# A change to a kernel

A Trainium2 kernel in raw Bass. Each change is traced through the code before it is run; then its result is given, and at the end why.

## The inputs

From the reference program:

~~~python
kernel_name = 'mk_xattn_ffn_d2_seqx_r2_b8a53c'
~~~

The reference program's inputs, by name, type and shape:

~~~text
x: float32 [16, 100, 512]
ctx_1024: float32 [16, 722, 512]
L0_xattn_Wq: float32 [1024, 512]
L0_xattn_bq: float32 [1024]
L0_xattn_Wk: float32 [1024, 512]
L0_xattn_bk: float32 [1024]
L0_xattn_Wv: float32 [1024, 512]
L0_xattn_bv: float32 [1024]
L0_xattn_Wo: float32 [512, 1024]
L0_xattn_bo: float32 [512]
L0_ffn_Wg: float32 [512, 8]
L0_ffn_W1: float32 [8, 512, 2048]
L0_ffn_b1: float32 [8, 2048]
L0_ffn_W2: float32 [8, 2048, 512]
L0_ffn_b2: float32 [8, 512]
L1_xattn_Wq: float32 [512, 512]
L1_xattn_bq: float32 [512]
L1_xattn_Wkv: float32 [512, 1024]
L1_xattn_bkv: float32 [1024]
L1_xattn_Wproj: float32 [512, 512]
L1_xattn_bproj: float32 [512]
L1_ffn_Wr: float32 [512, 8]
L1_ffn_br: float32 [8]
L1_ffn_W1: float32 [8, 512, 512]
L1_ffn_b1: float32 [8, 512]
L1_ffn_W2: float32 [8, 512, 512]
L1_ffn_b2: float32 [8, 512]
~~~

## The kernel

This version passes the check below. Parts that the changes do not touch are left out, as marked.

~~~python
from contextlib import ExitStack
import concourse.bass as bass
from concourse import mybir
import numpy as np
F32 = mybir.dt.float32
F32R = mybir.dt.float32r
F16 = mybir.dt.float16
BF16 = mybir.dt.bfloat16
I32 = mybir.dt.int32
U32 = mybir.dt.uint32
ALU = mybir.AluOpType
ACT = mybir.ActivationFunctionType
AX_X = mybir.AxisListType.X
P = 128
NB = 16
NQ = 100
NT = NB * NQ
NK = 722
D = 512
# ... lines 20 to 28 left out
E = 8
REP = P // E
EPS = 1e-5
SLOT_MAX = 200
ROWS = NT + SLOT_MAX
TABLE_W = D + E
# ... lines 35 to 42 left out
        last = nc.tensor.matmul(out, w, m, start=(first and n == 0), stop=(final and n == len(todo) - 1))
    return last
class Chain:
    def __init__(self, eng, sem, start=0):
        self.eng, self.sem, self.start, self.n = eng, sem, start, 0
# ... lines 48 to 52 left out
    def link(self, ins):
        self.step(ins)
        self.wait()
def wait_first(eng, sem, value, passed):
    eng.wait_ge(sem, value)
    eng.sem_inc(passed, 1)
class Stage:
# ... lines 60 to 67 left out
    def sb(self, name, shape, dt):
        return self.ctx.enter_context(self.nc.sbuf_tensor(f"{self.tag}_{name}", shape, dt))
    def ps(self, name, shape, dt=F32):
        return self.ctx.enter_context(self.nc.psum_tensor(f"{self.tag}_{name}", shape, dt))
    def sem(self, name):
        self.sems.append(self.nc.alloc_semaphore(f"{self.tag}_{name}"))
        return self.sems[-1]
# ... lines 75 to 94 left out
        st = Stage(nc, ctx, "setup")
# ... lines 96 to 105 left out
def query_stage(nc, tag, ident, x_rows, wq_t, bq_cols, scale, queries, shared, ctx_t, ctx_parts, split_here, first_pass):
# ... lines 107 to 116 left out
    with ExitStack() as ctx:
        st = Stage(nc, ctx, tag)
# ... lines 119 to 131 left out
        xp = [st.ps(f"xp{i}", [P, DC, P]) for i in range(4)]
# ... lines 133 to 143 left out
        with nc.Block() as block:
# ... lines 145 to 248 left out
            def _(act):
# ... lines 250 to 274 left out
                for g in range(NG):
                    for t in range(T):
# ... lines 277 to 282 left out
                        nc.scalar.activation(q_val[:, t % 2], qp[n % 4][:], ACT.Identity, bias=bias_s[:, t:t + 1],
                                             scale=scale).then_inc(q_val_done, 1)
# ... lines 285 to 333 left out
        for bank in sorted(range(banks), key=lambda i: ended.index(users[i][-1]) if users[i] else i - banks):
# ... lines 335 to 341 left out
def attention_pass(nc, tag, ident, HP, shared, ctx_t, ctx_parts, split_here, passes, bk_cols, bv_cols, queries, attended, wo_t):
# ... lines 343 to 375 left out
    with ExitStack() as ctx:
        st = Stage(nc, ctx, tag)
# ... lines 378 to 387 left out
        HALF = P // 2
# ... lines 389 to 420 left out
        passed = st.sem("passed")
# ... lines 422 to 488 left out
        def slots(b, par, last, engine):
# ... lines 490 to 512 left out
        with nc.Block() as block:
# ... lines 514 to 688 left out
            def _(act):
# ... lines 690 to 705 left out
                def program(b, par, last, half_b):
                    for s in slots(b, par, last, "act"):
# ... lines 708 to 741 left out
                        elif s[0] == "values":
# ... lines 743 to 745 left out
                            to, of = slice(at * HALF, (at + 1) * HALF), slice((1 - at) * HALF, (2 - at) * HALF)
# ... lines 747 to 751 left out
            def _(dve):
# ... lines 753 to 783 left out
                def program(b, par, last, half_b):
                    for s in slots(b, par, last, "dve"):
# ... lines 786 to 815 left out
                        elif s[0] == "values":
# ... lines 817 to 824 left out
                            nc.vector.tensor_tensor(pv_rest[rows], lo, pv_rest[rows], ALU.add).then_inc(lo_added, 1)
# ... lines 826 to 834 left out
def output_stage(nc, tag, ident, x_rows, weights, T, bo, attended, wg, bg_cols, acc, table, logits_t, logits, gated, keep, ahead_w, w1, w2):
    x_all, xn, zero, gate, gates, stored = keep
    CG = 4
    NG = NB // CG
    with ExitStack() as ctx:
        st = Stage(nc, ctx, tag)
        ln = layernorm_buffers(st)
        stats, moments, veps, std, rstd, _ = ln
# ... lines 843 to 851 left out
        passed = st.sem("passed")
        with ExitStack() as inner:
# ... lines 854 to 864 left out
            with nc.Block() as block:
# ... lines 866 to 884 left out
                def _(pool):
                    wait_first(pool, b_in, 16, passed)
                    for b in range(0, NB, 2):
                        if b % X_PART == 0:
                            wait_first(pool, x_in[b // X_PART], 16, passed)
                        nc.gpsimd.tensor_tensor(x_all[:, b:b + 2], x_all[:, b:b + 2],
                                                bo_all[:, :].unsqueeze(1).broadcast_to([NQ, 2, D]), ALU.add).then_inc(x_biased, 1)
                    wait_first(pool, g_in, 32, passed)
                    nc.gpsimd.tensor_copy(g_hi[:], g_raw[:]).then_inc(g_hi_done, 1)
                    pool.wait_ge(g_hi_done, 1)
                    nc.gpsimd.tensor_tensor(g_lo[:], g_raw[:], f32(g_hi[:]), ALU.subtract).then_inc(g_lo_done, 1)
                    pool.wait_ge(g_lo_done, 1)
                @block.scalar
                def _(act):
                    for b in range(NB):
# ... lines 900 to 902 left out
                        nc.scalar.activation(o_hi[:, par], o_raw[:, par], ACT.Copy).then_inc(o_hi_done, 1)
                @block.vector
                def _(dve):
                    nc.vector.memset(zero[:], 0.0)
                    def split(b, par):
                        dve.wait_ge(o_hi_done, b + 1)
                        nc.vector.tensor_tensor(o_lo[:, par], o_raw[:, par], f32(o_hi[:, par]),
                                                ALU.subtract).then_inc(o_lo_done, 1)
                    def add(i, par):
                        dve.wait_ge(y_done[par], i + 1)
                        cur = x_all[:, i * 2 + par]
                        nc.vector.tensor_tensor(cur, yp[par][0:NQ, :], cur, ALU.add).then_inc(y_read[par], 1)
# ... lines 915 to 938 left out
        with ExitStack() as inner:
# ... lines 940 to 942 left out
            xp = [it.ps(f"xp{i}", [P, DC, P]) for i in range(4)]
# ... lines 944 to 953 left out
            with nc.Block() as block:
                @block.sync
                def _(sp):
                    rows = lambda t, w: t[0:NT, w].rearrange("(b p) d -> p b d", p=NQ)
                    sp.dma_start(rows(acc, slice(0, D)), x_all[:]).then_inc(stored, 16)
                    w1_raw, w2_raw, _, w_early = ahead_w
                    for q in range(1 if gated else 2):
                        e, part = divmod(q, w1.shape[2] // TW)
                        cols = slice(part * TW, (part + 1) * TW)
                        sp.dma_start(w1_raw[:, q], w1[e, :, cols].rearrange("(c p) n -> p c n", p=P)).then_inc(w_early[q], 16)
                        sp.dma_start(w2_raw[:, q], w2[e, cols, :].rearrange("(c p) n -> p c n", p=P)).then_inc(w_early[q], 16)
                    for r in range(SLOT_MAX // NQ):
                        at = slice(NT + r * NQ, NT + (r + 1) * NQ)
                        sp.dma_start(acc[at, :], zero[:, 0:D]).then_inc(stored, 16)
                        sp.dma_start(table[at, :], zero[:]).then_inc(stored, 16)
                    sp.wait_ge(rows_ready, 1)
                    sp.dma_start(rows(table, slice(0, D)), xn[:]).then_inc(stored, 16)
                @block.vector
                def _(dve):
                    chain = Chain(dve, step)
                    layernorm_scales(nc, dve, chain, ln, var_ready, std_ready)
                    def split_low(b):
                        dve.wait_ge(xt_hi_done, b + 1)
                        cols = slice(b * NQ, (b + 1) * NQ)
                        nc.vector.tensor_tensor(xt_lo[:, :, cols], xp[b % 4][:, :, 0:NQ], f32(xt_hi[:, :, cols]),
                                                ALU.subtract).then_inc(xt_lo_done, 1)
                    def copy_logits(g):
                        dve.wait_ge(l_done, g + 1)
                        nc.vector.tensor_scalar(logits_t[:, g * CG * NQ:(g + 1) * CG * NQ], lp[g % 2][:], bg[:, 0:1], None,
                                                ALU.add).then_inc(l_copied, 1)
                    for b in range(NB):
                        nc.vector.tensor_scalar(xn[:, b, :], x_all[:, b, :], moments[:, b, 0:1], rstd[:, b:b + 1],
                                                ALU.subtract, ALU.mult).then_inc(xn_ready, 1)
# ... lines 987 to 996 left out
                    nc.vector.tensor_copy(logits[:], tp[0:NQ]).then_inc(lt_copied, 1)
                    if gated:
                        dve.wait_ge(lt_copied, 1)
                        chain.link(nc.vector.tensor_reduce(top[:], logits[:], AX_X, ALU.max))
                        nc.vector.tensor_tensor(soft[:], logits[:], top[:, :].unsqueeze(2).broadcast_to([NQ, NB, E]),
                                                ALU.subtract).then_inc(shifted, 1)
# ... lines 1003 to 1005 left out
                        nc.vector.tensor_copy(gates[:], gate[:, :].unsqueeze(2).broadcast_to([NQ, NB, E])).then_inc(gates_ready, 1)
                        dve.wait_ge(gates_ready, 1)
                @block.scalar
                def _(act):
                    act.wait_ge(var_ready, 1)
                    nc.scalar.activation(std[:], veps[:], ACT.Sqrt).then_inc(std_ready, 1)
                    for b in range(NB):
                        act.wait_ge(xt_done, b + 1)
                        nc.scalar.activation(xt_hi[:, :, b * NQ:(b + 1) * NQ], xp[b % 4][:, :, 0:NQ],
                                             ACT.Copy).then_inc(xt_hi_done, 1)
# ... lines 1016 to 1018 left out
                    else:
                        act.wait_ge(lt_copied, 1)
                        nc.scalar.activation(gates[:], logits[:], ACT.Sigmoid).then_inc(gates_ready, 1)
                        act.wait_ge(gates_ready, 1)
                @block.tensor
                def _(pe):
# ... lines 1025 to 1031 left out
                    for b in range(NB):
# ... lines 1033 to 1035 left out
                        for c in range(DC):
                            last = nc.tensor.transpose(xp[b % 4][:, c, 0:NQ], xn[:, b, c * P:(c + 1) * P],
                                                       ident[0:NQ, 0:NQ])
                        last.then_inc(xt_done, 1)
                        if b % CG == CG - 2 and b > CG:
                            router(b // CG - 1)
                    router(NG - 1)
                    pe.wait_ge(l_copied, NG)
# ... lines 1044 to 1053 stand in the diff
        tri = st.sb("tri", [NQ, NQ], BF16)
        ones = st.sb("ones", [NQ, NQ], BF16)
        slot_id = st.sb("slot_id", [NQ, NQ], F16)
        token = st.sb("token", [NQ, NB, 2], F16)
        dummy = st.sb("dummy", [NQ, NS], F32)
# ... lines 1059 to 1061 left out
        hundred = st.sb("hundred", [NQ, NB, E], F32)
        unit = st.sb("unit", [NQ, NB, E], F32)
        hot = st.sb("hot", [NQ, 2, NB, NQ], F16)
# ... lines 1065 to 1075 stand in the diff
            same = st.sb("same", [P, P], BF16)
            lane = st.sb("lane", [P, 1], I32)
            lane_f = st.sb("lane_f", [P, 1], F32)
# ... lines 1079 to 1106 left out
        def search(dve, chain):
# ... lines 1108 to 1128 left out
            for j in range(8):
# ... lines 1130 to 1135 left out
                nc.vector.tensor_scalar(enough[:], cnt[:], float(slots), None, ALU.is_ge).then_inc(enough_ready, 1)
# ... lines 1137 to 1153 left out
            nc.vector.tensor_tensor(eq[:], logits[:], value, ALU.is_equal).then_inc(eq_ready, 1)
# ... lines 1155 to 1158 left out
            nc.vector.tensor_tensor(chosen[:], tmp[:], gt[:], ALU.add).then_inc(chosen_ready, 1)
        with nc.Block() as block:
            @block.sync
            def _(sp):
                rows = lambda w: table[0:NT, w].rearrange("(b p) d -> p b d", p=NQ)
                with nc.allow_non_contiguous_dma(reason="eight gates at the end of each row"):
                    sp.dma_start(rows(slice(D, TABLE_W)), gates[:]).then_inc(stored, 16)
                if gated:
                    e, part = divmod(1, w1.shape[2] // TW)
# ... lines 1168 to 1174 stand in the diff
                for raw, high in ((w1_raw, even[0]), (w2_raw, even[2])):
                    for c in range(DC):
                        nc.scalar.activation(high[:, c], raw[:, 0, c], ACT.Copy)
            @block.gpsimd
            def _(pool):
# ... lines 1180 to 1189 left out
                nc.gpsimd.iota(dummy[:], pattern=[[NQ, NS]], base=NT, channel_multiplier=1,
                               allow_small_or_imprecise_dtypes=True).then_inc(consts, 1)
                if choose == "tokens":
                    nc.gpsimd.iota(diff[:], pattern=[[-1, P]], base=P, channel_multiplier=1).then_inc(consts, 1)
                    nc.gpsimd.iota(lane[:], pattern=[[0, 1]], base=0, channel_multiplier=1).then_inc(consts, 1)
# ... lines 1195 to 1200 stand in the diff
                chain = Chain(dve, step)
                dve.wait_ge(consts, NCONST)
                if choose == "tokens":
                    search(dve, chain)
                else:
                    chain.link(nc.vector.tensor_reduce(top[:], logits[:], AX_X, ALU.max))
# ... lines 1207 to 1222 left out
                chain.link(nc.vector.scalar_tensor_tensor(out=unit[:], in0=hundred[:], scalar=float(-NQ), in1=place[:],
                                                          op0=ALU.mult, op1=ALU.add))
                for s in range(NS):
                    ins = nc.vector.tensor_scalar(marks[:, :, :, s, 1], hundred[:], float(s), None, ALU.is_equal)
                chain.link(ins)
                number = token[:, :, 0:1].broadcast_to([NQ, NB, E])
# ... lines 1229 to 1247 stand in the diff
                if choose == "tokens":
                    for j in range(8):
                        pe.wait_ge(enough_ready, j + 1)
# ... lines 1251 to 1254 left out
                    running_count(pe, eq, counted)
                pe.wait_ge(chosen_ready, 1)
                running_count(pe, chosen, counted)
# ... lines 1258 to 1267 stand in the diff
    NQD = FF // (FQ * P)
    FT = FQ * NQD
    XR = 4
    TURN_AT = 1
    with ExitStack() as ctx:
        st = Stage(nc, ctx, tag)
        w1_raw, w2_raw, even, w_early = ahead_w
        w1_hi, w1_lo = (even[0], st.sb("w1_hi", [P, DC, FQ * P], F32R)), (even[1], st.sb("w1_lo", [P, DC, FQ * P], F32R))
        w2_hi, w2_lo = (even[2], st.sb("w2_hi", [P, FQ, D], F32R)), (even[3], st.sb("w2_lo", [P, FQ, D], F32R))
        b1 = st.sb("b1", [P, E * FT], F32)
# ... lines 1278 to 1284 stand in the diff
        h_hi = st.sb("h_hi", [P, 2, slots], F32R)
        h_lo = st.sb("h_lo", [P, 2, slots], F32R)
        y_val = st.sb("y_val", [NQ, NS, D], F32)
        yp = [st.ps(f"yp{s}", [P, D]) for s in range(NS)]
        hp = [st.ps(f"hp{i}", [P, slots]) for i in range(2)]
        xp = [st.ps(f"xp{i}", [P, DC, P]) for i in range(2)]
# ... lines 1291 to 1294 left out
        rows_set, gathered = st.sem("rows_set"), [[st.sem(f"gathered{i}_{s}") for s in range(NS)] for i in range(XR)]
        x_gated = st.sem("x_gated")
# ... lines 1297 to 1299 left out
        scattered, passed = st.sem("scattered"), st.sem("passed")
        def experts(program):
            for e in range(E):
# ... lines 1303 to 1308 stand in the diff
                def load(i, u):
                    e, q, par = i * 2 + u // NQD, u % NQD, u % 2
                    cols = slice(q * FQ * P, (q + 1) * FQ * P)
                    sp.dma_start(w1_raw[:, par], w1[bass.ds(e, 1), :, cols].rearrange("o (c p) n -> p (o c) n", p=P)
                                 ).then_inc(w_in[par], 16)
                    sp.dma_start(w2_raw[:, par], w2[bass.ds(e, 1), cols, :].rearrange("o (c p) n -> p (o c) n", p=P)
                                 ).then_inc(w_in[par], 16)
                sp.dma_start(b1[:], b1_cols).then_inc(b_in, 16)
                def program(e, ep, i, last):
                    for q in range(NQD):
# ... lines 1319 to 1325 stand in the diff
                            load(i, u + 2)
                        if q == 0:
                            sp.wait_ge(y_biased, (i * 2) * NS)
                            sp.dma_start(b2_all[:, ep], b2[bass.ds(e, 1), :].rearrange("o d -> (o d)").partition_broadcast(NQ)
                                         ).then_inc(b2_in[ep], 16)
                experts(program)
            @block.gpsimd
            def _(pool):
# ... lines 1334 to 1349 stand in the diff
                    wait_first(pool, rows_to_set, e + 1, passed)
                    for s in range(NS):
                        wait_first(pool, y_ready, e * NS + s + 1, passed)
                        nc.gpsimd.indirect_dma_start(
                            out=acc, out_offset=bass.IndirectOffsetOnAxis(ap=rows_to[:, ep, s:s + 1], axis=0),
                            in_=y_val[:, s], in_offset=None, compute_op=ALU.add).then_inc(scattered, 16)
                experts(program)
                wait_first(pool, scattered, E * (16 * NS), passed)
# ... lines 1358 to 1368 stand in the diff
                        nc.scalar.activation(xe_hi[:, par, :, s * NQ:(s + 1) * NQ], xp[s % 2][:, :, 0:NQ],
                                             ACT.Copy).then_inc(x_hi, 1)
                def w_high(par, uses, c):
# ... lines 1372 to 1375 left out
                    nc.scalar.activation(w1_hi[par][:, c], w1_raw[:, par, c], ACT.Copy).then_inc(w1_hi_d, 1)
                    nc.scalar.activation(w2_hi[par][:, c], w2_raw[:, par, c], ACT.Copy).then_inc(w2_hi_d, 1)
# ... lines 1378 to 1380 left out
                def program(e, ep, i, last):
                    for q in range(NQD):
                        u = ep * NQD + q
                        for f in range(FQ):
                            m = (e * NQD + q) * FQ + f
                            act.wait_ge(h_done, m + 1)
                            nc.scalar.activation(h_val[:, f % 2], hp[f % 2][:], act_func,
                                                 bias=b1[:, bass.ds(m, 1)]).then_inc(h_val_d, 1)
                            nc.scalar.activation(h_hi[:, f % 2], hp[f % 2][:], act_func,
                                                 bias=b1[:, bass.ds(m, 1)]).then_inc(h_hi_d, 1)
# ... lines 1391 to 1398 left out
            def _(dve):
                def x_low(e, par):
                    for s in range(NS):
                        dve.wait_ge(x_hi, e * NS + s + 1)
                        cols = slice(s * NQ, (s + 1) * NQ)
                        nc.vector.tensor_tensor(xe_lo[:, par, :, cols], xp[s % 2][:, :, 0:NQ], f32(xe_hi[:, par, :, cols]),
                                                ALU.subtract).then_inc(x_lo, 1)
                def w_low(n, par, c):
                    if n > 0:
                        dve.wait_ge(w1_hi_d, (n - 1) * FQ + c + 1)
                    nc.vector.tensor_tensor(w1_lo[par][:, c], w1_raw[:, par, c], f32(w1_hi[par][:, c]),
                                            ALU.subtract).then_inc(w1_lo_d, 1)
                    if n > 0:
                        dve.wait_ge(w2_hi_d, (n - 1) * FQ + c + 1)
                    nc.vector.tensor_tensor(w2_lo[par][:, c], w2_raw[:, par, c], f32(w2_hi[par][:, c]),
                                            ALU.subtract).then_inc(w2_lo_d, 1)
# ... lines 1415 to 1417 left out
                def program(e, ep, i, last):
                    for q in range(NQD):
                        for f in range(FQ):
# ... lines 1421 to 1423 left out
                            nc.vector.tensor_tensor(h_lo[:, f % 2], h_val[:, f % 2], f32(h_hi[:, f % 2]),
                                                    ALU.subtract).then_inc(h_lo_d, 1)
# ... lines 1426 to 1431 left out
                    for s in range(NS):
                        dve.wait_ge(y_done, e * NS + s + 1)
# ... lines 1434 to 1440 stand in the diff
            def _(pe):
                def turn(e):
                    par = e % XR
                    for s in range(NS):
# ... lines 1445 to 1451 stand in the diff
                def program(e, ep, i, last):
                    def second(q, f):
# ... lines 1454 to 1470 left out
                    for q in range(NQD):
                        par = (ep * NQD + q) % 2
                        pe.wait_ge(w1_lo_d, (e * NQD + q + 1) * FQ)
                        for f in range(FQ):
# ... lines 1475 to 1480 left out
                            if before is not None:
                                second(*before)
# ... lines 1483 to 1489 stand in the diff
    NQD = FF // (FQ * P)
    FT = FQ * NQD
    with ExitStack() as ctx:
        st = Stage(nc, ctx, tag)
        w1_raw, w2_raw, even, w_early = ahead_w
        w1_hi, w1_lo = (even[0], st.sb("w1_hi", [P, DC, FQ * P], F32R)), (even[1], st.sb("w1_lo", [P, DC, FQ * P], F32R))
        w2_hi, w2_lo = (even[2], st.sb("w2_hi", [P, FQ, D], F32R)), (even[3], st.sb("w2_lo", [P, FQ, D], F32R))
        b1 = st.sb("b1", [P, E * FT], F32)
# ... lines 1498 to 1504 stand in the diff
        h_hi = st.sb("h_hi", [P, 2, slots], F32R)
        h_lo = st.sb("h_lo", [P, 2, slots], F32R)
        y_cols = st.sb("y_cols", [P, DC, slots], F32)
        y_val = st.sb("y_val", [NQ, NS, D], F32)
        yp = [st.ps(f"yp{c}", [P, slots]) for c in range(DC)]
        hp = [st.ps(f"hp{i}", [P, slots]) for i in range(2)]
        xp = [st.ps(f"xp{i}", [P, DC, P]) for i in range(2)]
# ... lines 1512 to 1515 left out
        rows_set, gathered = st.sem("rows_set"), [[st.sem(f"gathered{i}_{s}") for s in range(NS)] for i in range(2)]
# ... lines 1517 to 1519 left out
        scattered, passed = st.sem("scattered"), st.sem("passed")
        def experts(program):
            for e in range(E):
                program(e, e % 2, e // 2, e >= E - 2)
        def ahead(ep, last):
# ... lines 1525 to 1530 stand in the diff
                def load(i, u):
                    e, q, par = i * 2 + u // NQD, u % NQD, u % 2
                    cols = slice(q * FQ * P, (q + 1) * FQ * P)
                    sp.dma_start(w1_raw[:, par], w1[bass.ds(e, 1), :, cols].rearrange("o (c p) n -> p (o c) n", p=P)
                                 ).then_inc(w_in[par], 16)
                    sp.dma_start(w2_raw[:, par], w2[bass.ds(e, 1), cols, :].rearrange("o (c p) n -> p (o c) n", p=P)
                                 ).then_inc(w_in[par], 16)
                sp.dma_start(b1[:], b1_cols).then_inc(b_in, 16)
                sp.dma_start(b2[:], b2_cols).then_inc(b_in, 16)
                def program(e, ep, i, last):
                    for q in range(NQD):
# ... lines 1542 to 1548 stand in the diff
                            load(i, u + 2)
                experts(program)
            @block.gpsimd
# ... lines 1552 to 1561 stand in the diff
                    nc.gpsimd.tensor_copy(rows_to[:, par], slot_rows[:, bass.ds(e * NS, NS)]).then_inc(rows_to_set, 1)
                    wait_first(pool, rows_to_set, e + 1, passed)
                    for s in range(NS):
                        wait_first(pool, y_ready, e * NS + s + 1, passed)
# ... lines 1566 to 1572 stand in the diff
                        scatter(e - 1, 1 - ep)
                    if ahead(ep, last):
                        gather(e + 1, 1 - ep)
                experts(program)
                wait_first(pool, scattered, (E - 1) * (16 * NS), passed)
                scatter(E - 1, 1)
                wait_first(pool, scattered, E * (16 * NS), passed)
            @block.scalar
            def _(act):
                def x_high(e, par):
                    for s in range(NS):
                        act.wait_ge(x_turned, e * NS + s + 1)
                        nc.scalar.activation(xe_hi[:, par, :, s * NQ:(s + 1) * NQ], xp[s % 2][:, :, 0:NQ],
                                             ACT.Copy).then_inc(x_hi, 1)
                def w_high(par, uses, c):
# ... lines 1588 to 1591 left out
                    nc.scalar.activation(w1_hi[par][:, c], w1_raw[:, par, c], ACT.Copy).then_inc(w1_hi_d, 1)
                    nc.scalar.activation(w2_hi[par][:, c], w2_raw[:, par, c], ACT.Copy).then_inc(w2_hi_d, 1)
                def y_bias(e):
                    act.wait_ge(y_turned, e * NS)
                    for c in range(DC):
                        act.wait_ge(y_done, e * DC + c + 1)
                        nc.scalar.activation(y_cols[:, c], yp[c][:], ACT.Identity,
                                             bias=b2[:, bass.ds(e * DC + c, 1)]).then_inc(y_biased, 1)
                x_high(0, 0)
                act.wait_ge(b_in, 32)
                def program(e, ep, i, last):
                    for q in range(NQD):
                        u = ep * NQD + q
                        for f in range(FQ):
                            m = (e * NQD + q) * FQ + f
                            act.wait_ge(h_done, m + 1)
                            nc.scalar.activation(h_val[:, f % 2], hp[f % 2][:], act_func,
                                                 bias=b1[:, bass.ds(m, 1)]).then_inc(h_val_d, 1)
                            nc.scalar.activation(h_hi[:, f % 2], hp[f % 2][:], act_func,
                                                 bias=b1[:, bass.ds(m, 1)]).then_inc(h_hi_d, 1)
# ... lines 1612 to 1618 left out
            def _(dve):
                def x_low(e, par):
                    for s in range(NS):
                        dve.wait_ge(x_hi, e * NS + s + 1)
                        cols = slice(s * NQ, (s + 1) * NQ)
                        nc.vector.tensor_tensor(xe_lo[:, par, :, cols], xp[s % 2][:, :, 0:NQ], f32(xe_hi[:, par, :, cols]),
                                                ALU.subtract).then_inc(x_lo, 1)
                def w_low(n, par, c):
                    if n > 0:
                        dve.wait_ge(w1_hi_d, (n - 1) * FQ + c + 1)
                    nc.vector.tensor_tensor(w1_lo[par][:, c], w1_raw[:, par, c], f32(w1_hi[par][:, c]),
                                            ALU.subtract).then_inc(w1_lo_d, 1)
                    if n > 0:
                        dve.wait_ge(w2_hi_d, (n - 1) * FQ + c + 1)
                    nc.vector.tensor_tensor(w2_lo[par][:, c], w2_raw[:, par, c], f32(w2_hi[par][:, c]),
                                            ALU.subtract).then_inc(w2_lo_d, 1)
                def y_gate(e, par):
# ... lines 1636 to 1642 stand in the diff
                    w_low(0, 0, c)
                x_low(0, 0)
                def program(e, ep, i, last):
                    for q in range(NQD):
                        for f in range(FQ):
# ... lines 1648 to 1650 left out
                            nc.vector.tensor_tensor(h_lo[:, f % 2], h_val[:, f % 2], f32(h_hi[:, f % 2]),
                                                    ALU.subtract).then_inc(h_lo_d, 1)
# ... lines 1653 to 1661 left out
            def _(pe):
                def turn_back(e):
                    for s in range(NS):
                        pe.wait_ge(y_biased, e * DC + DC)
                        if s >= 2:
                            pe.wait_ge(y_ready, e * NS + s - 1)
                        for c in range(DC):
                            last = nc.tensor.transpose(xp[s % 2][0:NQ, c], y_cols[:, c, s * NQ:(s + 1) * NQ], ident[:])
# ... lines 1670 to 1681 stand in the diff
                def program(e, ep, i, last):
                    def second(q, f):
                        m = (e * NQD + q) * FQ + f
# ... lines 1685 to 1718 left out
def two_layers_kernel(nc, a, out):
    scratch = lambda name, shape, dt=F32: nc.dram_tensor(name, shape, dt).ap()
    with ExitStack() as ctx:
        ident = ctx.enter_context(nc.sbuf_tensor("ident", [P, P], F32))
# ... lines 1723 to 1730 left out
        for layer in layers:
# ... lines 1732 to 1738 left out
            acc = layer["acc"] = out if n == 1 else scratch(f"acc{n}", (ROWS, D))
            table = scratch(f"table{n}", (ROWS, TABLE_W))
            hd = layer["inner"] // layer["heads"]
            with ExitStack() as early:
# ... lines 1743 to 1750 left out
                attention_pass(nc, f"a{n}", ident, HP, shared, a["ctx_t"], parts, n == 0, passes, g("bk"), g("bv"),
                               queries, attended, g("wo"))
            with ExitStack() as mid:
                even = [weights[:, i].rearrange("p (c n) -> p c n", c=DC) for i in range(4)]
# ... lines 1755 to 1760 stand in the diff
                    keep = (hold.sb("x", [NQ, NB, D], F32), hold.sb("xn", [NQ, NB, D], F32),
                            hold.sb("zero", [NQ, TABLE_W], F32), hold.sb("gate", [NQ, NB], F32),
                            hold.sb("gates", [NQ, NB, E], F32), hold.sem("stored"))
                    logits_t = short.enter_context(nc.sbuf_tensor(f"logits_t{n}", [P, NT], F32))
                    logits = short.enter_context(nc.sbuf_tensor(f"logits{n}", [NQ, NB, E], F32))
# ... lines 1766 to 1775 stand in the diff
    from concourse.bass_utils import run_bass_kernel_spmd as _run
    i = {k: np.asarray(v) for k, v in inputs.items()}
# ... lines 1778 to 1806 left out
~~~

## The check

Each version is built for the chip and then run in the instruction-level simulator with its race detector on. The run must end, and the outputs must be finite and agree with the reference within bounds. A version can fail by a data race, a semaphore race, a deadlock, NaN or inf, wrong values, a read of memory that it has not written, or a refusal by the build. The simulator fills memory that was never written with NaN and refuses most reads of bytes that still belong to an earlier tile. The race detector takes semaphore waits and drains, with what follows from them, as order. Queue order serves between TensorE's matmuls and transposes, except in the row-tile case below; on another engine it does not order a compute instruction's write after an earlier compute instruction's read, whatever the distance. It also counts as data races, when nothing orders them, two engines on one PSUM bank and 32-partition quadrant, reads included; two matmuls from different row tiles of one tiling mode into one bank and quadrant; and two Pool instructions in which different Q7 cores both read or both write the same 16 partitions, the cores being counted from each operand's start partition. A wait on an engine's compute instruction covers its earlier compute instructions. Most reads of SBUF or PSUM bytes last written under another tensor's name are refused, padding included.

## Change 1, to the kernel above

~~~diff
--- before.py
+++ after.py
@@ -1044,10 +1044,11 @@
                     for b in range(NB):
                         last = nc.tensor.transpose(tp[0:NQ, b], logits_t[0:E, b * NQ:(b + 1) * NQ], ident[0:E, 0:E])
                     last.then_inc(lt_done, 1)
-def route_stage(nc, tag, ident, logits_t, logits, choose, slots, capacity, slot_rows, table, gated, keep, ahead_w, w1, w2):
+def route_stage(nc, tag, ident, logits_t, logits, choose, slots, capacity, slot_rows, table, gated, keep, ahead_w, w1, w2, first_x):
     x_all, xn, zero, gate, gates, stored = keep
     w1_raw, w2_raw, even, w_early = ahead_w
     NS = slots // NQ
+    x_first, x_first_in, rows_first = first_x
     EXP_ONES = 0x7F800000
     with ExitStack() as ctx:
         st = Stage(nc, ctx, tag)
@@ -1065,11 +1066,14 @@
         marks = st.sb("marks", [NQ, NB, E, NS, 2], F16)
         count_ps = st.ps("count_ps", [P, NB, E])
         rows_ps = st.ps("rows_ps", [P, E * NS, 2])
+        rows0_ps = st.ps("rows0_ps", [P, NS, 2])
         tmp = st.sb("tmp", [NQ, NB, E], F32)
         tmp2 = st.sb("tmp2", [NQ, E, NS], F32)
         tmp3 = st.sb("tmp3", [NQ, E, NS], F32)
+        STORED = 16 * (3 + 2 * (SLOT_MAX // NQ))
         step, counted, chosen_ready = st.sem("step"), st.sem("counted"), st.sem("chosen_ready")
         hot_ready, hot_used = st.sem("hot_ready"), st.sem("hot_used")
+        first_ready, passed = st.sem("first_ready"), st.sem("passed")
         consts, zero_made = st.sem("consts"), st.sem("zero_made")
         if choose == "tokens":
             diff = st.sb("diff", [P, P], I32)
@@ -1168,7 +1172,7 @@
                     cols = slice(part * TW, (part + 1) * TW)
                     sp.dma_start(w1_raw[:, 1], w1[e, :, cols].rearrange("(c p) n -> p c n", p=P)).then_inc(w_early[1], 16)
                     sp.dma_start(w2_raw[:, 1], w2[e, cols, :].rearrange("(c p) n -> p c n", p=P)).then_inc(w_early[1], 16)
-                sp.wait_ge(stored, 16 * (3 + 2 * (SLOT_MAX // NQ)))
+                sp.wait_ge(stored, STORED)
             @block.scalar
             def _(act):
                 act.wait_ge(w_early[0], 32)
@@ -1195,6 +1199,13 @@
                 else:
                     nc.gpsimd.iota(rank[:], pattern=[[0, NB], [-1, E]], base=E, channel_multiplier=0,
                                    allow_small_or_imprecise_dtypes=True).then_inc(consts, 1)
+                wait_first(pool, first_ready, 1, passed)
+                wait_first(pool, stored, STORED, passed)
+                for s in range(NS):
+                    nc.gpsimd.indirect_dma_start(
+                        out=x_first[:, s], out_offset=None, in_=table,
+                        in_offset=bass.IndirectOffsetOnAxis(ap=rows_first[:, s:s + 1], axis=0)
+                    ).then_inc(x_first_in[s], 16)
             NCONST = 8 if choose == "tokens" else 7
             @block.vector
             def _(dve):
@@ -1229,19 +1240,25 @@
                 for s in range(NS):
                     ins = nc.vector.tensor_tensor(marks[:, :, :, s, 0], marks[:, :, :, s, 1], number, ALU.mult)
                 chain.link(ins)
+                ps = rows_ps[0:NQ].rearrange("p (e s) c -> p e s c", e=E)
                 for e in range(E):
                     if e >= 2:
                         dve.wait_ge(hot_used, e - 1)
+                    if e == 2:
+                        chain.link(nc.vector.tensor_tensor(tmp2[:, 0], rows0_ps[0:NQ, :, 1], dummy[:], ALU.mult))
+                        chain.link(nc.vector.tensor_tensor(tmp3[:, 0], dummy[:], tmp2[:, 0], ALU.subtract))
+                        chain.link(nc.vector.tensor_tensor(tmp2[:, 0], rows0_ps[0:NQ, :, 0], tmp3[:, 0], ALU.add))
+                        chain.link(nc.vector.tensor_copy(slot_rows[:, 0:NS], tmp2[:, 0]))
+                        chain.link(nc.vector.tensor_copy(slot_rows[:, E * NS:(E + 1) * NS], tmp2[:, 0]))
+                        nc.vector.tensor_copy(rows_first[:], tmp2[:, 0]).then_inc(first_ready, 1)
                     nc.vector.tensor_tensor(hot[:, e % 2], slot_id[:, :].unsqueeze(1).broadcast_to([NQ, NB, NQ]),
                                             unit[:, :, e:e + 1].broadcast_to([NQ, NB, NQ]), ALU.is_equal).then_inc(hot_ready, 1)
                 dve.wait_ge(hot_used, E)
-                ps = rows_ps[0:NQ].rearrange("p (e s) c -> p e s c", e=E)
-                dm = dummy[:, :].unsqueeze(1).broadcast_to([NQ, E, NS])
-                chain.link(nc.vector.tensor_tensor(tmp2[:], ps[:, :, :, 1], dm, ALU.mult))
-                chain.link(nc.vector.tensor_tensor(tmp3[:], dm, tmp2[:], ALU.subtract))
-                chain.link(nc.vector.tensor_tensor(tmp2[:], ps[:, :, :, 0], tmp3[:], ALU.add))
-                chain.link(nc.vector.tensor_copy(slot_rows[:, 0:E * NS].rearrange("p (e s) -> p e s", e=E), tmp2[:]))
-                chain.link(nc.vector.tensor_copy(slot_rows[:, E * NS:(E + 1) * NS], tmp2[:, 0, :]))
+                dm = dummy[:, :].unsqueeze(1).broadcast_to([NQ, E - 1, NS])
+                chain.link(nc.vector.tensor_tensor(tmp2[:, 1:E], ps[:, 1:E, :, 1], dm, ALU.mult))
+                chain.link(nc.vector.tensor_tensor(tmp3[:, 1:E], dm, tmp2[:, 1:E], ALU.subtract))
+                chain.link(nc.vector.tensor_tensor(tmp2[:, 1:E], ps[:, 1:E, :, 0], tmp3[:, 1:E], ALU.add))
+                chain.link(nc.vector.tensor_copy(slot_rows[:, NS:E * NS].rearrange("p (e s) -> p e s", e=E - 1), tmp2[:, 1:E]))
             @block.tensor
             def _(pe):
                 pe.wait_ge(consts, NCONST)
@@ -1258,10 +1275,11 @@
                 for e in range(E):
                     pe.wait_ge(hot_ready, e + 1)
                     for b in range(NB):
-                        last = nc.tensor.matmul(rows_ps[0:NQ, e * NS:(e + 1) * NS, :], hot[:, e % 2, b], marks[:, b, e],
+                        to = rows_ps[0:NQ, e * NS:(e + 1) * NS, :] if e else rows0_ps[0:NQ]
+                        last = nc.tensor.matmul(to, hot[:, e % 2, b], marks[:, b, e],
                                                 start=(b == 0), stop=(b == NB - 1))
                     last.then_inc(hot_used, 1)
-def ffn_stage(nc, tag, ident, table, acc, slot_rows, w1, b1_cols, w2, b2, slots, act_func, ahead_w):
+def ffn_stage(nc, tag, ident, table, acc, slot_rows, w1, b1_cols, w2, b2, slots, act_func, ahead_w, first_x):
     NS = slots // NQ
     FF = w1.shape[2]
     FQ = 4
@@ -1278,7 +1296,8 @@
         b2_all = st.sb("b2", [NQ, 2, D], F32)
         rows_from = st.sb("rows_from", [NQ, XR, NS], U32)
         rows_to = st.sb("rows_to", [NQ, 2, NS], U32)
-        xg = st.sb("xg", [NQ, XR, NS, TABLE_W], F32)
+        x_first, x_first_in, _ = first_x
+        xg_own = st.sb("xg", [NQ, XR, NS, TABLE_W], F32)
         xe_hi = st.sb("xe_hi", [P, 2, DC, slots], F32R)
         xe_lo = st.sb("xe_lo", [P, 2, DC, slots], F32R)
         h_val = st.sb("h_val", [P, 2, slots], F32)
@@ -1303,6 +1322,13 @@
                 program(e, e % 2, e // 2, e >= E - 2)
         def ahead(ep, last):
             return not (last and ep == 1)
+        def xg(e, s):
+            return x_first[:, s] if e == 0 else xg_own[:, e % XR, s]
+        def here(eng, e, s):
+            if e == 0:
+                eng.wait_ge(x_first_in[s], 16)
+            else:
+                eng.wait_ge(gathered[e % XR][s], (e // XR + (e % XR > 0)) * 16)
         with nc.Block() as block:
             @block.sync
             def _(sp):
@@ -1319,7 +1345,7 @@
                         u = ep * NQD + q
                         if e == 0 and q == 0:
                             for s in range(NS):
-                                sp.wait_ge(gathered[0][s], 16)
+                                sp.wait_ge(x_first_in[s], 16)
                         if not last or u + 2 < 2 * NQD:
                             sp.wait_ge(w1_lo_d, (e * NQD + q + 1) * FQ)
                             sp.wait_ge(w2_lo_d, (e * NQD + q + 1) * FQ)
@@ -1334,16 +1360,16 @@
                 def gather(e):
                     par = e % XR
                     nc.gpsimd.tensor_copy(rows_from[:, par], slot_rows[:, bass.ds(e * NS, NS)]).then_inc(rows_set, 1)
-                    wait_first(pool, rows_set, e + 1, passed)
+                    wait_first(pool, rows_set, e, passed)
                     for s in range(NS):
                         nc.gpsimd.indirect_dma_start(
-                            out=xg[:, par, s], out_offset=None, in_=table,
+                            out=xg_own[:, par, s], out_offset=None, in_=table,
                             in_offset=bass.IndirectOffsetOnAxis(ap=rows_from[:, par, s:s + 1], axis=0)
                         ).then_inc(gathered[par][s], 16)
-                gather(0)
                 gather(1)
+                gather(2)
                 def program(e, ep, i, last):
-                    if e + 2 < E:
+                    if 0 < e and e + 2 < E:
                         gather(e + 2)
                     wait_first(pool, scattered, e * (16 * NS), passed)
                     nc.gpsimd.tensor_copy(rows_to[:, ep], slot_rows[:, bass.ds(e * NS, NS)]).then_inc(rows_to_set, 1)
@@ -1358,11 +1384,10 @@
             @block.scalar
             def _(act):
                 def x_scale(e):
-                    ring = e % XR
                     for s in range(NS):
-                        act.wait_ge(gathered[ring][s], (e // XR + 1) * 16)
-                        nc.scalar.activation(xg[:, ring, s, 0:D], xg[:, ring, s, 0:D], ACT.Copy,
-                                             scale=xg[:, ring, s, D + e:D + e + 1]).then_inc(x_gated, 1)
+                        here(act, e, s)
+                        nc.scalar.activation(xg(e, s)[:, 0:D], xg(e, s)[:, 0:D], ACT.Copy,
+                                             scale=xg(e, s)[:, D + e:D + e + 1]).then_inc(x_gated, 1)
                 def x_high(e, par):
                     for s in range(NS):
                         act.wait_ge(x_turned, e * NS + s + 1)
@@ -1434,7 +1459,7 @@
                         nc.vector.tensor_tensor(y_val[:, s], yp[s][0:NQ, :], b2_all[:, ep], ALU.add).then_inc(y_biased, 1)
                     for s in range(NS):
                         dve.wait_ge(y_biased, e * NS + s + 1)
-                        gate = xg[:, e % XR, s, bass.ds(e + D, 1)]
+                        gate = xg(e, s)[:, e + D:e + D + 1]
                         nc.vector.tensor_scalar(y_val[:, s], y_val[:, s], gate, None, ALU.mult).then_inc(y_ready, 1)
                 experts(program)
             @block.tensor
@@ -1445,7 +1470,7 @@
                         pe.wait_ge(x_gated, e * NS + s + 1)
                         pe.wait_ge(x_lo, e * NS + max(s - 1, 0))
                         for c in range(DC):
-                            last = nc.tensor.transpose(xp[s % 2][:, c, 0:NQ], xg[:, par, s, c * P:(c + 1) * P],
+                            last = nc.tensor.transpose(xp[s % 2][:, c, 0:NQ], xg(e, s)[:, c * P:(c + 1) * P],
                                                        ident[0:NQ, 0:NQ])
                         last.then_inc(x_turned, 1)
                 turn(0)
@@ -1483,7 +1508,7 @@
                             before = (q, f)
                     second(*before)
                 experts(program)
-def ffn_stage_turned(nc, tag, ident, table, acc, slot_rows, w1, b1_cols, w2, b2_cols, slots, act_func, ahead_w):
+def ffn_stage_turned(nc, tag, ident, table, acc, slot_rows, w1, b1_cols, w2, b2_cols, slots, act_func, ahead_w, first_x):
     NS = slots // NQ
     FF = w1.shape[2]
     FQ = 4
@@ -1498,7 +1523,8 @@
         b2 = st.sb("b2", [P, E * DC], F32)
         rows_from = st.sb("rows_from", [NQ, 2, NS], U32)
         rows_to = st.sb("rows_to", [NQ, 2, NS], U32)
-        xg = st.sb("xg", [NQ, 2, NS, TABLE_W], F32)
+        x_first, x_first_in, _ = first_x
+        xg_own = st.sb("xg", [NQ, 2, NS, TABLE_W], F32)
         xe_hi = st.sb("xe_hi", [P, 2, DC, slots], F32R)
         xe_lo = st.sb("xe_lo", [P, 2, DC, slots], F32R)
         h_val = st.sb("h_val", [P, 2, slots], F32)
@@ -1525,6 +1551,13 @@
             return not (last and ep == 1)
         def before(i, ep):
             return i * 2 + ep > 0
+        def xg(e, s):
+            return x_first[:, s] if e == 0 else xg_own[:, e % 2, s]
+        def here(eng, e, s):
+            if e == 0:
+                eng.wait_ge(x_first_in[s], 16)
+            else:
+                eng.wait_ge(gathered[e % 2][s], (e // 2 + (e % 2 > 0)) * 16)
         with nc.Block() as block:
             @block.sync
             def _(sp):
@@ -1542,7 +1575,7 @@
                         u = ep * NQD + q
                         if e == 0 and q == 0:
                             for s in range(NS):
-                                sp.wait_ge(gathered[0][s], 16)
+                                sp.wait_ge(x_first_in[s], 16)
                         if not last or u + 2 < 2 * NQD:
                             sp.wait_ge(w1_lo_d, (e * NQD + q + 1) * FQ)
                             sp.wait_ge(w2_lo_d, (e * NQD + q + 1) * FQ)
@@ -1552,10 +1585,10 @@
             def _(pool):
                 def gather(e, par):
                     nc.gpsimd.tensor_copy(rows_from[:, par], slot_rows[:, bass.ds(e * NS, NS)]).then_inc(rows_set, 1)
-                    wait_first(pool, rows_set, e + 1, passed)
+                    wait_first(pool, rows_set, e, passed)
                     for s in range(NS):
                         nc.gpsimd.indirect_dma_start(
-                            out=xg[:, par, s], out_offset=None, in_=table,
+                            out=xg_own[:, par, s], out_offset=None, in_=table,
                             in_offset=bass.IndirectOffsetOnAxis(ap=rows_from[:, par, s:s + 1], axis=0)
                         ).then_inc(gathered[par][s], 16)
                 def scatter(e, par):
@@ -1566,7 +1599,6 @@
                         nc.gpsimd.indirect_dma_start(
                             out=acc, out_offset=bass.IndirectOffsetOnAxis(ap=rows_to[:, par, s:s + 1], axis=0),
                             in_=y_val[:, s], in_offset=None, compute_op=ALU.add).then_inc(scattered, 16)
-                gather(0, 0)
                 def program(e, ep, i, last):
                     if before(i, ep):
                         wait_first(pool, scattered, (e - 1) * (16 * NS), passed)
@@ -1636,7 +1668,7 @@
                     dve.wait_ge(scattered, e * (16 * NS))
                     for s in range(NS):
                         dve.wait_ge(y_turned, e * NS + s + 1)
-                        gate = xg[:, par, s, bass.ds(e + D, 1)]
+                        gate = xg(e, s)[:, e + D:e + D + 1]
                         nc.vector.tensor_scalar(y_val[:, s], xp[s % 2][0:NQ].rearrange("p c n -> p (c n)"), gate,
                                                 None, ALU.mult).then_inc(y_ready, 1)
                 for c in range(FQ):
@@ -1670,12 +1702,12 @@
                         last.then_inc(y_turned, 1)
                 def turn(e, par, gathers):
                     for s in range(NS):
-                        pe.wait_ge(gathered[par][s], gathers * 16)
+                        here(pe, e, s)
                         pe.wait_ge(x_lo, e * NS + max(s - 1, 0))
                         if s < 2 and e > 1:
                             pe.wait_ge(y_ready, (e - 1) * NS - 1 + s)
                         for c in range(DC):
-                            last = nc.tensor.transpose(xp[s % 2][:, c, 0:NQ], xg[:, par, s, c * P:(c + 1) * P],
+                            last = nc.tensor.transpose(xp[s % 2][:, c, 0:NQ], xg(e, s)[:, c * P:(c + 1) * P],
                                                        ident[0:NQ, 0:NQ])
                         last.then_inc(x_turned, 1)
                 turn(0, 0, 1)
@@ -1755,6 +1787,9 @@
                 early_w = Stage(nc, mid, f"e{n}")
                 ahead_w = (early_w.sb("w1_raw", [P, 2, DC, TW], F32), early_w.sb("w2_raw", [P, 2, DC, TW], F32), even,
                            [early_w.sem(f"w_early{q}") for q in range(2)])
+                NS = layer["slots"] // NQ
+                first_x = (early_w.sb("x_first", [NQ, NS, TABLE_W], F32), [early_w.sem(f"x_first_in{s}") for s in range(NS)],
+                           early_w.sb("rows_first", [NQ, NS], U32))
                 slot_rows = mid.enter_context(nc.sbuf_tensor(f"slot_rows{n}", [NQ, (E + 1) * (layer["slots"] // NQ)], U32))
                 with ExitStack() as short:
                     hold = Stage(nc, short, f"k{n}")
@@ -1766,10 +1801,10 @@
                     output_stage(nc, f"o{n}", ident, rows, weights, T, g("bo"), attended, g("wg"), g("bg"), acc, table,
                                  logits_t, logits, layer["gated"], keep, ahead_w, g("w1"), g("w2"))
                     route_stage(nc, f"r{n}", ident, logits_t, logits, layer["choose"], layer["slots"],
-                                layer["capacity"], slot_rows, table, layer["gated"], keep, ahead_w, g("w1"), g("w2"))
+                                layer["capacity"], slot_rows, table, layer["gated"], keep, ahead_w, g("w1"), g("w2"), first_x)
                 ffn = ffn_stage_turned if n == 0 else ffn_stage
                 ffn(nc, f"f{n}", ident, table, acc, slot_rows, g("w1"), g("b1"), g("w2"), g("b2"),
-                          layer["slots"], layer["func"], ahead_w)
+                          layer["slots"], layer["func"], ahead_w, first_x)
 def kernel(**inputs):
     import concourse.bacc as _bacc
     from concourse import mybir as _mybir
~~~

### Trace

1. The hunks in order.
- `route_stage` takes `first_x`. It adds PSUM `rows0_ps`, the constant `STORED`, and semaphores `first_ready` and `passed`.
- SP's `stored` wait uses `STORED`.
- Pool waits for `first_ready` and `stored`, then gathers expert 0's rows into `x_first`.
- DVE computes expert 0's rows at `e == 2`, and the other seven after the loop.
- PE sends expert 0's matmuls to `rows0_ps`.
- `ffn_stage`: `xg` becomes a function over `x_first` and `xg_own`; `here` gives the wait counts; `gather(0)` goes and `gather(2)` moves forward; the `rows_set` wait drops by one; ACT, DVE, PE and SP read the new names.
- `ffn_stage_turned`: the same, on a ring of 2, except that no gather moves forward and ACT does not change.
- The caller allocates `x_first`, `x_first_in` and `rows_first` in `mid`.

2. `STORED` is 16 * (3 + 2 * 2) = 112. The increments on `stored` are acc from `x_all` (16), two zero rounds of two DMAs (64), `xn` into the table (16) and gates (16), in total 112. Only the full total satisfies the wait, so every table write has landed. By the Trainium skill's DMA page, a DMA that reads what another wrote must wait for the full completion count, and Pool does so before issuing. Padding rows NT to NT+199 are among those writes, so a dummy index reads written data.

3. Could the early `x_first` gather read rows that are not ready? DVE does `nc.vector.tensor_copy(rows_first[:], tmp2[:, 0]).then_inc(first_ready, 1)`, and Pool waits for 1. The destination is [NQ, NS] U32 and the source [NQ, NS] F32, the same conversion that fills `slot_rows`. `rows_first` has no other writer, and it lives in `mid`, so the DMA may still read it after the route block ends. `x_first` is in `mid` too. Closed by `first_ready`.

4. The DVE loop by hand. For e=0 and e=1, `hot` halves 0 and 1 are written and `hot_ready` reaches 2. At e=2 the wait is `hot_used >= 1`, so PE has finished all sixteen matmuls of expert 0. The three arithmetic instructions are each linked: `tmp2[:, 0]`, then `tmp3[:, 0]`, then `tmp2[:, 0]` again. The same-engine read-after-write and write-after-read pairs are therefore waited for. Both `slot_rows` copies are linked. Then `hot[:, 0]` is written. At e=7 the wait is `hot_used >= 6`; after the loop it is 8. Of `tmp2` and `tmp3` the last block writes only `tmp2[:, 1:E]` and `tmp3[:, 1:E]`, which cannot touch the bytes that the unlinked `rows_first` copy reads.

5. Can this cycle? PE waits for `hot_ready` 3 before expert 2, and DVE at e=2 needs only expert 0, whose inputs were released by `hot_ready` 1. Pool's wait holds up neither engine, and its printed iotas stand before it. No cycle.

6. While DVE reads `rows0_ps` at e=2, PE may be writing expert 1 into `rows_ps`. Do the two tensors share a bank? That would be a PSUM collision, which the Trainium skill's PSUM page describes for any two engines on one bank and quadrant. `rows0_ps` takes 8 * NS bytes per partition, `rows_ps` 64 * NS and `count_ps` 512, so unpadded allocation would put all three in one bank. The allocator is not printed. Evidence is in `ffn_stage_turned`: four `yp` and two `hp` tensors of [P, slots], at most 800 bytes each. Packed by bytes, `yp[2]` would span bytes 1600 to 2400 and cross a 2048-byte bank, so a matmul to it would leave its bank. Four `yp`, two `hp` and two `xp` at one bank each make exactly eight. Allocation by whole banks fits this passing layout and packing does not. The new tensor then has its own bank, and the suspicion closes on that inference.

7. Accumulation: expert 0 starts a group in `rows0_ps`, and experts 1 to 7 each start theirs in `rows_ps` one after another on PE. Clearing bits does not alter completed sums. Columns 0 to NS-1 of `rows_ps` are no longer written, and the final reads use `ps[:, 1:E, ...]`. Shapes: `dm` and `tmp2[:, 1:E]` are [NQ, 7, NS], and `slot_rows[:, NS:E * NS]` splits as 7 by NS. Each DVE operation has at most one PSUM tensor input.

8. `slot_rows` coverage: columns 0..NS-1 and 8*NS..9*NS-1 at e=2, NS..8*NS-1 at the end. All nine groups are written.

9. `ffn_stage` counts, XR=4. Calls are gather(1), gather(2), then gather(3) in program 1 up to gather(7) in program 5; program 0 skips. `rows_set` after gather(e) is e, matching `wait_first(pool, rows_set, e, passed)`. `here` gives e=1: 16; e=3: 16; e=4: (1+0)*16 = 16, the first use of ring 0; e=5: 32; e=7: 32. All agree with the increments.

10. Does moving gather(2) earlier overwrite something? Ring 2 is unused then. gather(5) in program 3 overwrites expert 1's ring 1. Pool already waited in program 2 for `y_ready` of expert 2, after DVE's last gate read for expert 1 and the reads upstream of it. The slack holds.

11. `ffn_stage_turned`, ring 2: gather(1) in program 0 makes `rows_set` 1 and waits for 1. `here` gives e=1: 16, e=2: 16 (first on ring 0), e=3: 32, e=6: 48, e=7: 64. Ring 0 gets e=2, 4, 6 and ring 1 gets e=1, 3, 5, 7, so these match. Reuse follows `scatter(e - 1, ...)`, which waits for that expert's `y_ready`.

12. Readers of `x_first`. In the turned stage PE waits on `x_first_in[s]` in `here`, and DVE's gate read follows `y_turned`. In the other, ACT waits, scales columns 0..511 in place, and PE waits for `x_gated`; the gate column D+0 is left alone. DVE's gate read comes after `y_biased`, downstream of PE. The gather fills all 520 columns of all 100 partitions under that name before any read. `e` is a Python integer from `for e in range(E)`, so the plain slices are static and legal.

13. The new `x_first_in` semaphores are 16-step, one per slot column, each with a single DMA. Their stage is `early_w`, which outlives the route stage. Stage clearing lines are left out. Growth is 2080 bytes times NS plus indices, 4168 at most; the total cannot be formed.

14. Weighing: no count, shape or order fails in the printed lines. The riskiest new access is DVE's read of `rows0_ps` during PE's writes of `rows_ps`, closed by `dve.wait_ge(hot_used, e - 1)` for the data and by whole-bank allocation for the bank. SBUF space remains a smaller doubt. The forecast is that the version passes.

Verdict before the run: it passes the check (chance of passing: 79 in 100).

### Result

The version passed the check. It also gave the right result on a Trainium2 chip.

## Why change 1 passed

A near version failed with a data race:

~~~text
PsumBankConflict: PSUM bank conflict (core 0): PE WRITE(r0_rows_ps) and the earlier DVE READ(r0_rows_ps) both use PSUM bank 1, partitions 0-31, and nothing orders them: the earlier instruction is DVE instruction #2443 and engine PE is only synchronized with DVE instructions through #2442.
Prior Instruction I-23303 : DVE TensorTensor wait:S[r0_hot_used]>=1 out=[dt.float32@r0_tmp2_set:[[32, 100], [1, 4]]] in=[dt.float32@r0_rows_ps_set+1:[[64, 100], [2, 4]], dt.float32@r0_dummy_set:[[4, 100], [1, 4]]] op=AluOpType.mult  update:S[r0_step]++1
[cut]
~~~

From that version to this one:

~~~diff
--- before.py
+++ after.py
@@ -1067,4 +1067,5 @@
         count_ps = st.ps("count_ps", [P, NB, E])
         rows_ps = st.ps("rows_ps", [P, E * NS, 2])
+        rows0_ps = st.ps("rows0_ps", [P, NS, 2])
         tmp = st.sb("tmp", [NQ, NB, E], F32)
         tmp2 = st.sb("tmp2", [NQ, E, NS], F32)
@@ -1245,7 +1246,7 @@
                         dve.wait_ge(hot_used, e - 1)
                     if e == 2:
-                        chain.link(nc.vector.tensor_tensor(tmp2[:, 0], ps[:, 0, :, 1], dummy[:], ALU.mult))
+                        chain.link(nc.vector.tensor_tensor(tmp2[:, 0], rows0_ps[0:NQ, :, 1], dummy[:], ALU.mult))
                         chain.link(nc.vector.tensor_tensor(tmp3[:, 0], dummy[:], tmp2[:, 0], ALU.subtract))
-                        chain.link(nc.vector.tensor_tensor(tmp2[:, 0], ps[:, 0, :, 0], tmp3[:, 0], ALU.add))
+                        chain.link(nc.vector.tensor_tensor(tmp2[:, 0], rows0_ps[0:NQ, :, 0], tmp3[:, 0], ALU.add))
                         chain.link(nc.vector.tensor_copy(slot_rows[:, 0:NS], tmp2[:, 0]))
                         chain.link(nc.vector.tensor_copy(slot_rows[:, E * NS:(E + 1) * NS], tmp2[:, 0]))
@@ -1275,5 +1276,6 @@
                     pe.wait_ge(hot_ready, e + 1)
                     for b in range(NB):
-                        last = nc.tensor.matmul(rows_ps[0:NQ, e * NS:(e + 1) * NS, :], hot[:, e % 2, b], marks[:, b, e],
+                        to = rows_ps[0:NQ, e * NS:(e + 1) * NS, :] if e else rows0_ps[0:NQ]
+                        last = nc.tensor.matmul(to, hot[:, e % 2, b], marks[:, b, e],
                                                 start=(b == 0), stop=(b == NB - 1))
                     last.then_inc(hot_used, 1)
~~~

The place most likely to break was DVE's early read of expert 0's rows at `e == 2`. `dve.wait_ge(hot_used, e - 1)` waits only for 1, so PE may already be running expert 1's matmuls, released by `hot_ready` 2. Different columns do not help: by the Trainium skill's PSUM page, two engines on one bank and 32-partition quadrant collide even at disjoint columns.

The near version read `ps[:, 0, :, 1]`, a slice of `rows_ps`, while PE wrote later experts into `rows_ps`. Its message names that pair: the DVE TensorTensor waiting for `r0_hot_used` >= 1, and a PE write to `r0_rows_ps`, both in PSUM bank 1, partitions 0-31, with nothing ordering them.

The differing lines close it. `rows0_ps = st.ps("rows0_ps", [P, NS, 2])` is a separate tensor, `to = ... if e else rows0_ps[0:NQ]` sends only expert 0 there, and both early reads use it. PE finished its last write to it before `hot_used` reached 1. That the new tensor has another bank follows from the pass, since the detector flags a shared one; the allocator is not printed.

In the kernel before the change, the `rows_ps` reads came after `dve.wait_ge(hot_used, E)`, when PE had finished all eight experts.

The trace in hindsight. Step 6 decided it: it named the collision that the near version met and closed it by whole-bank allocation, inferred from the layout because the allocator is not printed. The pass settles that doubt, and step 13's on space.

Step 10 holds: Pool waits in program 2 for `y_ready` of expert 2 before gather(5) in program 3. Expert 1's `y_ready` wait in program 1 already frees ring 1, so that wait is more than enough. Three statements took NS as at most 2. The message's patterns, 32 elements per row of `r0_tmp2` and 4 per row of `r0_dummy`, give NS = 4 in layer 0, which is the layer that `ffn_stage_turned` serves. So step 6's "at most 800 bytes each" is false: its `yp` and `hp` tensors take 1600 bytes, and packed by bytes `yp[1]` would already cross a bank, so the inference stands. Step 13's "4168 at most" is false too: the growth in layer 0 is 8336 bytes. Step 2's "a dummy index reads written data" holds only for NS = 2: at NS = 4 `dummy` reaches row NT+399, past the zeroed rows, and the printed lines do not show whether a slot of layer 0 stays unfilled. The other counts hold on recount: `STORED` 112; `here` 16, 16, 16, 32, 32 for ring 4 and 16, 16, 32, 48, 64 for ring 2. Step 13's semaphore clearing rested on left-out lines.

To carry over. When a change makes one engine read part of a PSUM tensor before another engine has finished writing the rest, check bank and quadrant rather than columns: the early part needs a bank or quadrant of its own, a wait for the last write, or a wait that holds the later writes until the read is done.
